# Edge linear as two 64-row matmul halves with the edge bias folded into gathered node rows

A Trainium2 kernel in raw Bass, reviewed for correctness before it was run.

## The reference

~~~python
import numpy as np
import jax
import jax.numpy as jnp
def _softmax(x, axis=-1):
    return jax.nn.softmax(x, axis=axis)
def _gelu(x):
    return jax.nn.gelu(x, approximate=True)
def _silu(x):
    return jax.nn.silu(x)
def _sigmoid(x):
    return jax.nn.sigmoid(x)
def _layernorm(x, axis=-1, eps=1e-05):
    m = jnp.mean(x, axis=axis, keepdims=True)
    v = jnp.var(x, axis=axis, keepdims=True)
    return (x - m) / jnp.sqrt(v + eps)
def _scatter_add(tgt, idx, src, axis=0):
    return tgt.at[idx].add(src)
def _segment_sum(src, seg, n):
    return jax.ops.segment_sum(src, seg, n)
kernel_name = 'mk_gnn_resnorm_d1_gnn_r8_3713f8'
def setup_inputs(seed: int=0):
    np.random.seed(seed)
    _w = jnp.asarray
    def _rec_inputs():
        import jax
        import jax.numpy as jnp
        _gk = jax.random.key(seed)
        x = -0.000202 + 1 * jax.random.normal(jax.random.fold_in(_gk, 1), (6250, 128), jnp.float32)
        src = jax.random.randint(jax.random.fold_in(_gk, 2), (200000,), 0, 6250, jnp.int32)
        dst = jnp.minimum((6250 * jax.random.uniform(jax.random.fold_in(_gk, 3), (200000,)) ** 2.0).astype(jnp.int32), 49999)
        _o = jnp.argsort(dst, stable=True)
        src = src[_o]
        dst = dst[_o]
        edge_attr_64 = -7.08334e-05 + 0.999895 * jax.random.normal(jax.random.fold_in(_gk, 11), (200000, 64), jnp.float32)
        return (x, src, dst, edge_attr_64)
    x, src, dst, edge_attr_64 = _rec_inputs()
    def _L0_gnn_setup():
        import jax, jax.numpy as jnp
        import numpy as np
        N = 6250
        E = 75000
        HID = 128
        EDIM = 64
        BN_EPS = 1e-05
        key = jax.random.key(seed)
        ks = jax.random.split(key, 10)
        s = 1.0 / np.sqrt(HID)
        se = 1.0 / np.sqrt(EDIM)
        return {'x': jax.random.normal(ks[0], (N, HID), jnp.float32), 'edge_attr': jax.random.normal(ks[1], (E, EDIM), jnp.float32), 'We': jax.random.uniform(ks[2], (EDIM, HID), jnp.float32, -se, se), 'be': jnp.zeros((HID,), jnp.float32), 'W1': jax.random.uniform(ks[3], (HID, HID), jnp.float32, -s, s), 'b1': jnp.zeros((HID,), jnp.float32), 'W2': jax.random.uniform(ks[4], (HID, HID), jnp.float32, -s, s), 'b2': jnp.zeros((HID,), jnp.float32), 'gamma': jnp.ones((HID,), jnp.float32), 'beta': jnp.zeros((HID,), jnp.float32), 'eps': jnp.zeros((), jnp.float32), 'edge_index': jax.random.randint(ks[5], (2, E), 0, N, jnp.int32)}
    _L0_gnn_all = _L0_gnn_setup()
    _L0_gnn_in = {k: v for k, v in _L0_gnn_all.items() if k in ('We', 'be', 'W1', 'b1', 'W2', 'b2', 'gamma', 'beta', 'eps')}
    del _L0_gnn_all
    return {'x': x, 'src': src, 'dst': dst, 'edge_attr_64': edge_attr_64, 'L0_gnn_We': _L0_gnn_in['We'], 'L0_gnn_be': _L0_gnn_in['be'], 'L0_gnn_W1': _L0_gnn_in['W1'], 'L0_gnn_b1': _L0_gnn_in['b1'], 'L0_gnn_W2': _L0_gnn_in['W2'], 'L0_gnn_b2': _L0_gnn_in['b2'], 'L0_gnn_gamma': _L0_gnn_in['gamma'], 'L0_gnn_beta': _L0_gnn_in['beta'], 'L0_gnn_eps': _L0_gnn_in['eps']}
def reference(x, src, dst, edge_attr_64, L0_gnn_We, L0_gnn_be, L0_gnn_W1, L0_gnn_b1, L0_gnn_W2, L0_gnn_b2, L0_gnn_gamma, L0_gnn_beta, L0_gnn_eps):
    import jax
    import jax.numpy as jnp
    def _L0_gnn_ref(x, edge_attr, We, be, W1, b1, W2, b2, gamma, beta, eps, edge_index):
        import jax, jax.numpy as jnp
        import numpy as np
        N = 6250
        E = 75000
        HID = 128
        EDIM = 64
        BN_EPS = 1e-05
        src, dst = (edge_index[0], edge_index[1])
        msg = jax.nn.relu(x[src] + edge_attr @ We + be)
        aggr = jax.ops.segment_sum(msg, dst, num_segments=N)
        h = (1.0 + eps) * x + aggr
        h = jax.nn.relu(h @ W1 + b1) @ W2 + b2
        mu = jnp.mean(h, axis=0)
        var = jnp.var(h, axis=0)
        h = (h - mu) * jax.lax.rsqrt(var + BN_EPS) * gamma + beta
        return jax.nn.relu(h) + x
    edge_index = jnp.stack([src, dst])
    x = _layernorm(x + _L0_gnn_ref(x, edge_attr_64, L0_gnn_We, L0_gnn_be, L0_gnn_W1, L0_gnn_b1, L0_gnn_W2, L0_gnn_b2, L0_gnn_gamma, L0_gnn_beta, L0_gnn_eps, edge_index), axis=-1)
    return x
_drawn_inputs = setup_inputs
def setup_inputs(seed=0):
    import zlib
    import numpy as np
    out = dict(_drawn_inputs(seed))
    spreads = {'L0_gnn_be': (0.0, 0.1),
     'L0_gnn_b1': (0.0, 2.0),
     'L0_gnn_b2': (0.0, 2.0),
     'L0_gnn_gamma': (1.0, 0.2),
     'L0_gnn_beta': (0.0, 0.1)}
    factors = {}
    for name, (base, spread) in spreads.items():
        noise = np.random.default_rng([zlib.crc32(name.encode()), seed]).standard_normal(out[name].shape)
        drawn = base * np.exp(spread * noise) if base else spread * noise
        out[name] = jnp.asarray(drawn.astype(out[name].dtype))
    for name, factor in factors.items():
        out[name] = (out[name] * factor).astype(out[name].dtype)
    return out
~~~

## The kernel before

This version passed the check below.

Parts that the change does not touch are left out, as marked.

~~~python
import concourse.bass as bass
from concourse import mybir
from contextlib import ExitStack
def gine_layer_kernel(
    nc: bass.Bass,
    x: bass.AP,
    xt: bass.AP,
    src_loop: bass.AP,
    src_row: bass.AP,
    src_col: bass.AP,
    dst_tiles: bass.AP,
    dst_last: bass.AP,
    eat: bass.AP,
    we: bass.AP,
    be: bass.AP,
    w1: bass.AP,
    b1: bass.AP,
    w2: bass.AP,
    b2: bass.AP,
    gamma: bass.AP,
    beta: bass.AP,
    eps: bass.AP,
    out: bass.AP,
):
# ... lines 25 to 28 left out
    ALU = mybir.AluOpType
    ACT = mybir.ActivationFunctionType
    AX = mybir.AxisListType
    P = 128
    N, HID = x.shape
    EDIM, E = eat.shape
    K = EDIM + 1
    EPS = 1e-5
    GROUP = 4
    WIN = 64
    SPAN = src_loop.shape[2] // GROUP
    PARTS = 2
    SLOTS = SPAN * PARTS
    TILES = SPAN * GROUP
    ITERS = src_loop.shape[0] // PARTS
    FULL = E // P
    REST = E - FULL * P
    GE = GROUP * P
    LOOPED = ITERS * SLOTS
    LASTT = FULL - LOOPED * GROUP
    GROUPS = LOOPED + 1
    LASTG = LOOPED
    assert 0 <= LASTT < GROUP and REST > 0
    NBLK = -(-N // P)
    BANKW = 512
    GBLK = -(-GROUPS // P)
    START = 1
    PIECE = -(-NBLK // 4)
    PIECES = [(b, min(PIECE, NBLK - b)) for b in range(0, NBLK, PIECE)]
    NQ = len(PIECES)
    SORTED = (3, 6, 9)
    STEPS = (((0, 1), ()), ((2, 3), ()), ((4, 5), ()), ((6, 7), ()), ((8, 9), ()), ((10, 11), ()),
             ((12, 13), ()), ((14, 15), ()), ((16, 17), ()), ((18, 19), (20,)))
    NS = len(SORTED)
    HALF = 2
    EDGES = HALF * P
    CAP = 32
    NPAIR = -(-NBLK // 2)
    PAIRS = 4
    NTILE = -(-NPAIR // PAIRS)
    ROTATE = 2
    LEAD = 2
    NSTEP = NS * NTILE
    FIRST = tuple(q for k in range(NS) for q in range(SLOTS) if k * NTILE in STEPS[q][0])
    GAP = tuple((FIRST[k] - FIRST[k - 1]) % SLOTS for k in range(NS))
    LOWT = 3
    LOWP = LOWT * PAIRS
    assert len(FIRST) == NS and (NPAIR - LOWP) * CAP <= 416
    FAR = 8192.0
    AHEAD = 1
    CH = 484
    EARLY = 12
    EARLY_N = EARLY * CH
    TAIL = (N - EARLY_N) // 4 * 2
    CHUNKS = [(c * CH, CH) for c in range(EARLY)] + [(EARLY_N, TAIL), (EARLY_N + TAIL, N - EARLY_N - TAIL)]
    BATCHES = [(0, 4), (4, 8), (12, 8), (20, 8), (28, 8), (36, 8), (44, 5)]
    BY_ACT = 4
    assert BATCHES[-1][0] + BATCHES[-1][1] == NBLK and N < FAR and EDGES <= 2 * P
    BANK = BANKW
    WALL = -(-N // BANK)
    SPLIT = [(0, 7), (7, WALL)]
    ctx = ExitStack()
    with ctx:
        def sb(name, shape, dt=fp32):
            return ctx.enter_context(nc.sbuf_tensor(name, shape, dt))
        def sem(name):
            return ctx.enter_context(nc.semaphore(name))
        accT = sb("accT", [HID, N + WIN])
        xT = sb("xT", [HID, N])
        ea = [sb(f"ea{h}", [K, TILES * P]) for h in range(PARTS)]
        xg = sb("xg", [P, SLOTS, GROUP, HID])
        msg = sb("msg", [P, 2, GROUP, HID])
        hot = sb("hot", [P, 2, GROUP, WIN])
        idxb = [sb(f"idxb{h}", [P, TILES], i32) for h in range(PARTS)]
        idx_last = sb("idx_last", [P, GROUP], i32)
        rel = sb("rel", [P, FULL + 1])
        base = sb("base", [P, GROUPS])
# ... lines 106 to 109 left out
        flagf = sb("flagf", [1, 4])
        iota_i = sb("iota_i", [P, P], i32)
        ident = sb("ident", [P, P])
        epsc = sb("epsc", [P, 2])
        ones = sb("ones", [P, P])
        wea = sb("wea", [K, HID])
        w1s = sb("w1s", [HID, HID])
        w2s = sb("w2s", [HID, HID])
        par = sb("par", [HID, 5])
        b1s, b2s, gms, bts, eps1 = (par[:, j:j + 1] for j in range(5))
        x3 = sb("x3", [P, NBLK, 3, HID], bf16)
        node = sb("node", [P, NBLK], i32)
        tri = sb("tri", [P, P], bf16)
# ... lines 123 to 160 left out
        SETS = [(halves, 4096), (halves, 4096 + SEL1 + SEL2), (spare, 4800)][0:NS]
# ... lines 162 to 172 left out
        ps = ctx.enter_context(nc.psum_tensor("ps", [P, 8, BANK], fp32))
        iota = ps[:, 6, 0:WIN]
        nodes = ps[:, 6, WIN:WIN + NBLK]
        cum = ps[:, 4, 416:416 + HALF * NPAIR].rearrange("p (t b) -> p t b", t=HALF)
        low_at = ps[0:NPAIR, 4, 468:468 + CAP]
        slot_at = ps[:, 4, 0:EDGES]
        found = ps[:, 5, 0:EDGES].rearrange("p (t n) -> p t n", t=HALF)
        def low_of_pairs(a, b):
            return ps[:, 4, 0:(b - a) * CAP]
        def ps_lin(k):
            return ps[:, k, :].rearrange("p (t n) -> p t n", t=GROUP)
        def ps_win():
            return ps[:, 2, 0:WIN]
        def ps_rows(p):
            return ps[:, (3, 7)[p % ROTATE], 0:3 * HID]
        s_xrow = sem("s_xrow")
        s_part = [sem("s_hi"), sem("s_mid")]
        s_rest = [sem("s_rest"), sem("s_least")]
        s_src = sem("s_src")
        s_own = sem("s_own")
        s_oh = sem("s_oh")
        s_cum = sem("s_cum")
        s_rank = sem("s_rank")
# ... lines 196 to 246 left out
        s_var = sem("s_var")
        s_lsd = sem("s_lsd")
        s_inv = sem("s_inv")
        s_shift = sem("s_shift")
        s_y = [sem(f"s_y{n}") for n in range(len(BATCHES))]
        s_out = sem("s_out")
        block = ctx.enter_context(nc.Block())
        def wait_apart(eng, semaphore, value):
            eng.wait_ge(semaphore, value)
            eng.sem_inc(s_apart, 1)
        LAST = [(j, P) for j in range(LASTT)] + [(LASTT, REST)]
        LAST_E0 = LASTG * GE
        def spans(i):
            return not isinstance(i, int) or START <= i < ITERS - AHEAD
        def special(i, g):
            return g in SORTED and spans(i)
# ... lines 263 to 269 left out
        def starting(i, g, x):
            j, q = frame(i, g, x)
            return [(j, k) for k in range(NS) if FIRST[k] == q and spans(j)]
        def steps(i, g, x, part):
            j, q = frame(i, g, x)
            return [(j, p) for p in STEPS[q][part] if spans(j)]
# ... lines 276 to 305 left out
        LATE = (ITERS - AHEAD) * SLOTS - 2
# ... lines 307 to 310 left out
        def shared(n):
            return (0, 0, 4, 0, 4, 4, 1)[n]
        def zt(b, rows):
            return ps[0:rows, b // 4 % 8, b % 4 * P:(b % 4 + 1) * P]
        @block.sync
        def _(sp):
            def load_idx(i, h):
                sp.dma_start(idxb[h][:, :], src_loop[PARTS * i + h]).then_inc(s_idx[h], 16)
            def load_ea(i, h):
                sp.dma_start(ea[h][0:EDIM, :], eat[:, bass.ds((PARTS * i + h) * (TILES * P), TILES * P)])\
                  .then_inc(s_ea[h], 16)
            sp.dma_start(idxb[0][:, :], src_loop[0]).then_inc(s_idx[0], 16)
            sp.dma_start(dsti[:, 0:FULL], dst_tiles).then_inc(s_dst, 16)
            sp.dma_start(dsti[0:REST, FULL:FULL + 1], dst_last).then_inc(s_dst, 16)
            sp.dma_start(ea[0][0:EDIM, :], eat[:, 0:TILES * P]).then_inc(s_ea[0], 16)
            load_idx(0, 1)
            load_ea(0, 1)
            for j, r in LAST:
                e0 = LAST_E0 + j * P
                sp.dma_start(idx_last[0:r, j:j + 1], src_col[e0:e0 + r, :]).then_inc(s_last, 16)
            sp.dma_start(src_all.rearrange("p (s t) -> p s t", t=TILES), src_loop.rearrange("s p t -> p s t"))\
              .then_inc(s_src, 16)
            def iteration(i):
                if isinstance(i, int) and i == 0:
                    return
                for h in range(PARTS):
                    for g in range(h * SPAN, (h + 1) * SPAN):
                        wait_apart(sp, s_xg[g], before(i, g))
                    load_idx(i, h)
                    wait_apart(sp, s_lin, (i - 1) * SLOTS + (h + 1) * SPAN)
                    load_ea(i, h)
            run(sp, iteration)
            sp.wait_ge(s_lin, (ITERS - 1) * SLOTS + SPAN)
            sp.dma_start(ea[0][0:EDIM, 0:E - LAST_E0], eat[:, LAST_E0:E]).then_inc(s_ea[0], 16)
            sp.wait_ge(s_flag, 1)
            general = sp.value_load(flag[0:1, 0:1], min_val=0, max_val=1)
            with sp.If(general > 0):
                def tile(t, r, n):
                    wait_apart(sp, g_sum, n * len(SPLIT))
                    sp.dma_start(g_idx[0:r, :], src_col[bass.ds(t * P, r), :]).then_inc(g_load, 16)
                    sp.dma_start(g_ea[0:EDIM, 0:r], eat[:, bass.ds(t * P, r)]).then_inc(g_load, 16)
                sp.dma_start(g_idx[0:P, :], src_col[0:P, :]).then_inc(g_load, 16)
                sp.dma_start(g_ea[0:EDIM, 0:P], eat[:, 0:P]).then_inc(g_load, 16)
                with sp.Fori(1, FULL) as t:
                    tile(t, P, t)
                tile(FULL, REST, FULL)
            for n, (b0, nb) in enumerate(BATCHES):
                sp.wait_ge(s_y[n], 1 + (shared(n) > 0))
                whole = nb if (b0 + nb) * P <= N else nb - 1
                sp.dma_start(out[b0 * P:(b0 + whole) * P, :].rearrange("(b p) h -> p b h", p=P),
                             y[:, b0:b0 + whole, :]).then_inc(s_out, 16)
                if whole < nb:
                    rows = N - (b0 + whole) * P
                    sp.dma_start(out[(b0 + whole) * P:N, :], y[0:rows, b0 + whole, :]).then_inc(s_out, 16)
            sp.wait_ge(s_out, 16 * (len(BATCHES) + (N % P > 0)))
        @block.gpsimd
        def _(pool):
            pool.memset(ident[:, :], 0.0).then_inc(s_const, 1)
            pool.iota(iota_i[:, :], pattern=[[1, P]], base=0, channel_multiplier=0).then_inc(s_const, 1)
            pool.iota(node[:, :], pattern=[[P, NBLK]], base=0, channel_multiplier=1).then_inc(s_const, 1)
            pool.wait_ge(s_const, 3)
            pool.affine_select(out=ident[:, :], in_=ident[:, :], compare_op=ALU.not_equal, fill=1.0,
                               base=0, pattern=[[-1, P]], channel_multiplier=1).then_inc(s_const, 1)
            def gather(slot, j, rows, index, done):
                pool.indirect_dma_start(
                    out=xg[0:rows, slot, j, :], out_offset=None, in_=x,
                    in_offset=bass.IndirectOffsetOnAxis(ap=index, axis=0)).then_inc(done, 16)
            def iteration(i):
                for g in range(SLOTS):
                    h, at = divmod(g * GROUP, TILES)
                    if at == 0:
                        wait_apart(pool, s_idx[h], (i + 1) * 16)
                    if not isinstance(i, int) or i:
                        wait_apart(pool, s_pre, (i - 1) * SLOTS + g + 1)
                    for j in range(GROUP - HALF * special(i, g)):
                        gather(g, j, P, idxb[h][:, at + j:at + j + 1], s_xg[g])
            run(pool, iteration)
            pool.wait_ge(s_last, 16 * len(LAST))
            pool.wait_ge(s_pre, (ITERS - 1) * SLOTS + 1)
            for j, r in LAST:
                gather(0, j, r, idx_last[0:r, j:j + 1], s_xg[0])
            pool.wait_ge(s_flag, 1)
            general = pool.value_load(flag[0:1, 0:1], min_val=0, max_val=1)
            with pool.If(general > 0):
                pool.wait_ge(s_h2[0], EARLY)
                pool.iota(iota_all[:, 0:N].bitcast(i32), pattern=[[1, N]], base=0, channel_multiplier=0)\
                    .then_inc(g_const, 1)
                def tile(r, n):
                    wait_apart(pool, g_load, (n + 1) * 32)
                    pool.indirect_dma_start(
                        out=g_xg[0:r, :], out_offset=None, in_=x,
                        in_offset=bass.IndirectOffsetOnAxis(ap=g_idx[0:r, :], axis=0)).then_inc(g_gat, 16)
                with pool.Fori(0, FULL) as t:
                    tile(P, t)
                tile(REST, FULL)
            pool.wait_ge(s_bn, 2)
            for n in range(BY_ACT, len(BATCHES)):
                b0, nb = BATCHES[n]
                a, b = b0 * P, min(N, (b0 + nb) * P)
                pool.tensor_scalar(accT[:, a:b], h2[:, a:b], bn_scale, bn_shift, ALU.mult, ALU.add)\
                    .then_inc(s_lift, 1)
                pool.wait_ge(s_lift, n - BY_ACT + 1)
                pool.tensor_scalar_max(accT[:, a:b], accT[:, a:b], 0.0).then_inc(s_relu[1], 1)
        @block.scalar
        def _(act):
            act.wait_ge(s_pro, 1)
            act.activation(epsc[:, 1:2], epsc[:, 0:1], ACT.Sqrt)
            act.dma_start(wea[0:EDIM, :], we).then_inc(s_we, 16)
            act.dma_start(wea[EDIM:K, :], be).then_inc(s_we, 16)
            act.dma_start(eps1, eps.partition_broadcast(P)).then_inc(s_we, 16)
            act.dma_start(xT[:, :], xt).then_inc(s_xt, 16)
            for j, v in enumerate((b1, b2, gamma, beta)):
                act.dma_start(par[:, j:j + 1], v).then_inc(s_small, 16)
            act.dma_start(w1s[:, :], w1).then_inc(s_small, 16)
            act.dma_start(w2s[:, :], w2).then_inc(s_small, 16)
            whole = N // P
            act.wait_ge(s_pro, 2)
            act.dma_start(xrow[:, 0:whole, :], x[0:whole * P, :].rearrange("(b p) h -> p b h", p=P))\
               .then_inc(s_xrow, 16)
            act.dma_start(xrow[0:N - whole * P, whole, :], x[whole * P:N, :]).then_inc(s_xrow, 16)
            act.wait_ge(s_xt, 16)
            act.wait_ge(s_pro, 3)
            act.activation(accT[:, 0:N], xT[:, :], ACT.Copy, scale=eps_plus1).then_inc(s_init, 1)
            act.activation(xT[:, :], xT[:, :], ACT.Copy, scale=2.0).then_inc(s_x2, 1)
            def hidden(c, z):
# ... lines 436 to 438 left out
                w = CHUNKS[c][1]
                act.activation(h1[:, c % 2, 0:w], ps[:, bank1(c), 0:w], ACT.Relu, bias=b1s).then_inc(s_h1[z], 1)
            def second(c, z):
                act.wait_ge(s_m2[z], c + 1)
                c0, w = CHUNKS[c]
                act.activation(h2[:, c0:c0 + w], ps[:, bank2(c), 0:w], ACT.Identity, bias=b2s)\
                   .then_inc(s_h2[z], 1)
            def part(q, which):
                if which:
                    act.wait_ge(s_rest[0], q + 1)
                else:
                    act.wait_ge(s_xrow, 32)
                a, b = PIECES[q][0], sum(PIECES[q])
                act.activation(x3[:, a:b, which, :], xrow[:, a:b, :], ACT.Copy).then_inc(s_part[which], 1)
            def keep_slots(j, k):
                b = batch(j, k)
                act.wait_ge(s_slot, b + 1)
                if not isinstance(b, int) or b:
                    act.wait_ge(s_sel2, 2 * b)
                act.activation(slotS[:, :], slot_at, ACT.Copy).then_inc(s_slotS, 1)
# ... lines 459 to 466 left out
            def take(j, p):
                act.wait_ge(s_join, at_step(j, p) + 1)
                act.activation(xg[:, SORTED[p // NTILE], GROUP - HALF:GROUP, :], found, ACT.Copy).then_inc(s_took, 1)
            def keep(i, g):
                for part in range(2):
# ... lines 472 to 478 left out
            def iteration(i):
                for g in range(SLOTS):
                    n = i * SLOTS + g
                    k = g % 2
                    keep(i, g)
                    act.wait_ge(s_pre, n + 1)
                    act.activation(msg[:, k, :, :], msg[:, k, :, :], ACT.Relu).then_inc(s_msg, 1)
                    if isinstance(i, int) and i == START - 1 and g < 2 * NQ:
                        part(g // 2, g % 2)
                    for j, b in starting(i, g, 3):
                        keep_slots(j, b)
                    for c in early(i, g):
                        if c == 0:
                            act.wait_ge(s_small, 16 * 6)
                        hidden(c, 0)
# ... lines 494 to 499 left out
            second(EARLY - 1, 0)
            act.wait_ge(s_pre, LASTG + 1)
            k = LASTG % 2
            act.activation(msg[:, k, 0:LASTT, :], msg[:, k, 0:LASTT, :], ACT.Relu).then_inc(s_msg, 1)
            act.activation(msg[0:REST, k, LASTT, :], msg[0:REST, k, LASTT, :], ACT.Relu).then_inc(s_msg, 1)
            with act.If(redo > 0):
                act.wait_ge(s_st, EARLY)
# ... lines 507 to 522 left out
            def deviation(n):
                b0, nb = BATCHES[n]
                act.wait_ge(s_var, n + 1)
                act.activation(ln[:, DEV, b0:b0 + nb], ln[:, VAR, b0:b0 + nb], ACT.Sqrt, bias=epsc[:, 0:1],
                               scale=1.0 / HID).then_inc(s_lsd, 1)
            normed(0)
            normed(1)
# ... lines 530 to 543 left out
        def _(dve):
            done = [0]
            def step(ins):
                done[0] += 1
                ins.then_inc(s_pro, 1)
                dve.wait_ge(s_pro, done[0])
            step(dve.memset(epsc[:, 0:1], EPS))
            step(dve.memset(xrow[:, NBLK - 1, :], 0.0))
            for h in range(2):
                dve.memset(ea[h][EDIM:K, :], 1.0)
            dve.wait_ge(s_we, 16 * 3)
            step(dve.tensor_scalar_add(eps_plus1, eps1, 1.0))
            dve.memset(accT[:, N:N + WIN], 0.0).then_inc(s_init, 1)
            dve.memset(ones[:, :], 1.0)
            dve.memset(lnst[:, NBLK - 1, :], 0.0)
            dve.memset(leastT[:, :], 0.0)
            dve.wait_ge(s_dst, 32)
            step(dve.memset(least[:, LASTG:GROUPS], float(N)))
            dve.tensor_copy(rel[0:REST, FULL:FULL + 1], dsti[0:REST, FULL:FULL + 1])
            step(dve.tensor_copy(rel[:, 0:FULL], dsti[:, 0:FULL]))
# ... lines 564 to 617 left out
            dve.nop().then_inc(s_tr, 1)
            def one_hot(n, k, first):
                if not first:
                    dve.wait_ge(s_win, n - 1)
                t0 = n * GROUP
                dve.tensor_tensor(
                    hot[:, k, :, :],
                    rel[:, bass.ds(t0, GROUP)].unsqueeze(2).to_broadcast([P, GROUP, WIN]),
                    iota.unsqueeze(1).to_broadcast([P, GROUP, WIN]), ALU.is_equal).then_inc(s_hot, 1)
            def add_x(i, g, n, first):
                dve.wait_ge(s_lin, n + 1)
                dve.wait_ge(s_xg[g], gathered(i, g))
                if special(i, g):
                    dve.wait_ge(s_took, batch(i, SORTED.index(g)) + 1)
                dve.tensor_tensor(msg[:, g % 2, :, :], ps_lin(g % 2), xg[:, g, :, :], ALU.add).then_inc(s_pre, 1)
            def first_tile(j, k):
                return (j * SLOTS + SORTED[k]) * GROUP + (GROUP - HALF)
            def pairs_of(j, k):
                t0 = first_tile(j, k)
                b = batch(j, k)
                if not isinstance(b, int) or b:
                    dve.wait_ge(s_slot, b)
                dve.tensor_tensor(oh[:, :, :], start_of[:, bass.ds(t0, HALF)].unsqueeze(2).to_broadcast([P, HALF, NPAIR]),
                                  starts[:, :].unsqueeze(1).to_broadcast([P, HALF, NPAIR]), ALU.is_equal)\
                   .then_inc(s_oh, 1)
            def ranks(j, b):
# ... lines 644 to 650 left out
                dve.wait_ge(s_own, k * 3 + 1)
                dve.tensor_reduce(rank[:, :], prod[:, :, :], AX.X, ALU.add).then_inc(s_own, 1)
                dve.wait_ge(s_own, k * 3 + 2)
                dve.tensor_tensor(slot[:, :], rank[:, :], start_of[:, bass.ds(t0, HALF)], ALU.add)
# ... lines 655 to 661 left out
            def spread_lows(j, k):
# ... lines 663 to 667 left out
                dve.tensor_tensor(lows[:, :, :], low_at.unsqueeze(1).to_broadcast([NPAIR, NPAIR, CAP]),
                                  ident[0:NPAIR, 0:NPAIR].unsqueeze(2).to_broadcast([NPAIR, NPAIR, CAP]), ALU.mult)\
                   .then_inc(s_lows, 1)
            def select(j, k, part):
                b = batch(j, k)
                p0, p1 = ((0, LOWP), (LOWP, NPAIR))[part]
                t0, t1 = ((0, LOWT), (LOWT, NTILE))[part]
                if not isinstance(j, int) or j > START:
                    dve.wait_ge(s_join, at_step(j - 1, k * NTILE + t1 - 1) + 1)
                dve.wait_ge(s_low, 2 * b + part + 1)
                dve.tensor_tensor(sel1[k][:, p0:p1, :, :],
                                  low_of_pairs(p0, p1).rearrange("p (b r) -> p b r", r=CAP).unsqueeze(2)
                                  .to_broadcast([P, p1 - p0, 2, CAP]),
                                  nodeu[:, :, :].unsqueeze(1).to_broadcast([P, p1 - p0, 2, CAP]), ALU.is_equal)\
                   .then_inc(s_sel1, 1)
                dve.wait_ge(s_slotS, b + 1)
                dve.tensor_tensor(sel2[k][:, t0:t1, :], slotS[:, :].unsqueeze(1).to_broadcast([P, t1 - t0, EDGES]),
                                  nodes[:, t0:t1].unsqueeze(2).to_broadcast([P, t1 - t0, EDGES]), ALU.is_equal)\
                   .then_inc(s_sel2, 1)
            def remains(q, which):
                a, b = PIECES[q][0], sum(PIECES[q])
                dve.wait_ge(s_part[which], q + 1)
                to = xrow[:, a:b, :] if which == 0 else x3[:, a:b, 2, :]
                dve.tensor_tensor(to, xrow[:, a:b, :], x3[:, a:b, which, :], ALU.subtract)\
                   .then_inc(s_rest[which], 1)
            def add_window(n, first=False, at=None):
                if at is None:
                    at = dve.value_load(basei[0:1, bass.ds(n, 1)], min_val=0, max_val=N - 1)
                dve.wait_ge(s_win, n + 1)
                if not first:
                    dve.wait_ge(s_acc, n)
                dve.tensor_tensor(accT[:, bass.ds(at, WIN)], accT[:, bass.ds(at, WIN)], ps_win(), ALU.add)\
                   .then_inc(s_acc, 1)
            held = []
            def add_before(n, g, first, at):
                if not first or g >= 2:
                    if first and g == 2:
                        dve.wait_ge(s_init, 2)
                    add_window(n - 2, first and g == 2, at)
            def iteration(i):
# ... lines 708 to 713 left out
                for g in range(SLOTS):
                    n = i * SLOTS + g
                    if special(i, g):
                        dve.wait_ge(s_rel, batch(i, SORTED.index(g)) + 1)
                    one_hot(n, g % 2, first and g < 2)
                    closing = isinstance(i, int) and i == ITERS - 1
# ... lines 720 to 736 left out
                    if isinstance(i, int) and i == START - 1:
                        if g == 0:
                            constants()
                        if g == 6:
                            dve.wait_ge(s_rest[1], 2)
                            dve.memset(rows3[:, NTILE - 1, :, :], 0.0).then_inc(s_clear, 1)
                        if g == 1:
                            split_sources()
                        if g % 2 == 0 and g < 2 * NQ:
                            remains(g // 2, 0)
                        if g % 2 and g >= 3:
                            remains((g - 3) // 2, 1)
                    for c in early(i, g):
                        if c >= 2:
                            stats(c - 2, 0)
                    if isinstance(i, int) and i == ITERS - 1:
                        if g == 0:
                            excess()
# ... lines 755 to 766 left out
            for j, r in LAST:
                last = dve.tensor_scalar(hot[0:r, k, j, :], iota[0:r, :], rel[0:r, LOOPED * GROUP + j:LOOPED * GROUP + j + 1],
                                         None, ALU.is_equal)
            last.then_inc(s_hot, 1)
            dve.wait_ge(s_lin, n + 1)
            dve.wait_ge(s_xg[0], gathered(ITERS - 1, 0) + 16 * len(LAST))
            for j, r in LAST:
                last = dve.tensor_tensor(msg[0:r, k, j, :], ps_lin(k)[0:r, j, :], xg[0:r, 0, j, :], ALU.add)
            last.then_inc(s_pre, 1)
            add_window(n - 2)
            add_window(n - 1)
            add_window(n)
            stats(EARLY - 2, 0)
            stats(EARLY - 1, 0)
            with dve.If(general > 0):
                dve.wait_ge(s_acc, GROUPS)
                dve.memset(g_ea[EDIM:K, :], 1.0).then_inc(g_const, 1)
                dve.wait_ge(g_const, 2)
                dve.tensor_copy(iota_all[:, 0:N], iota_all[:, 0:N].bitcast(i32)).then_inc(g_const, 1)
                dve.wait_ge(g_const, 3)
                STEPS = 10
                def tile(t, g, r, n):
# ... lines 789 to 798 left out
                    dve.tensor_scalar(g_dst[0:r, 1:2], g_far[0:r, 1:2], base[0:r, bass.ds(g, 1)], 1.0,
                                      ALU.add, ALU.add).then_inc(g_vec, 1)
                    wait(4)
                    dve.tensor_tensor(g_dst[0:r, 2:3], g_dst[0:r, 0:1], g_dst[0:r, 1:2], ALU.mult).then_inc(g_vec, 1)
# ... lines 803 to 807 left out
                    dve.wait_ge(g_gat, (n + 1) * 16)
                    dve.tensor_tensor(g_msg[0:r, :], ps[0:r, 7, 0:HID], g_xg[0:r, :], ALU.add).then_inc(g_vec, 1)
                    wait(7)
                    dve.tensor_scalar_max(g_msg[0:r, :], g_msg[0:r, :], 0.0).then_inc(g_vec, 1)
                    for m, (a, b) in enumerate(SPLIT):
                        dve.wait_ge(g_sum, n * len(SPLIT) + m + 1)
                        c0, c1 = a * BANK, min(N, b * BANK)
                        dve.tensor_tensor(accT[:, c0:c1], accT[:, c0:c1],
# ... lines 816 to 829 left out
            for c in range(EARLY, len(CHUNKS)):
                stats(c, 0)
            dve.wait_ge(s_st, len(CHUNKS))
            done[0] = len(CHUNKS)
            def stat(ins):
                done[0] += 1
                ins.then_inc(s_st, 1)
                dve.wait_ge(s_st, done[0])
            dve.bn_aggr(bn[:, 0:2], bnst[:, :, :].rearrange("p a b -> p (a b)")).then_inc(s_bn, 1)
            dve.wait_ge(s_bn, 1)
# ... lines 840 to 844 left out
            for n in range(len(BATCHES) + 1):
# ... lines 846 to 856 left out
                if n < len(BATCHES):
# ... lines 858 to 861 left out
                    dve.tensor_tensor(m, me, mo, ALU.add)
                    dve.tensor_tensor(v, qe, qo, ALU.add).then_inc(s_stat, 1)
                if n:
                    dve.wait_ge(s_inv, n)
# ... lines 866 to 868 left out
                if n < len(BATCHES):
# ... lines 870 to 872 left out
                    dve.wait_ge(s_stat, 3 * n + 3)
                    dve.tensor_tensor(v, v, u, ALU.add).then_inc(s_var, 1)
                if n and shared(n - 1):
                    dve.wait_ge(s_shift, n)
# ... lines 877 to 882 left out
        def _(pe):
# ... lines 884 to 889 left out
            pe.wait_ge(s_tr, 3)
            for b in range(GBLK):
                w = min(P, GROUPS - b * P)
                last = pe.matmul(ps[:, 4, b * P:b * P + w], ones[:, :], diag[:, b, 0:w], start=True, stop=True)
            last.then_inc(s_tr, 1)
            pe.wait_ge(s_tr, 5)
            pe.wait_ge(s_we, 16 * 3)
            def linear(h, at, k, tiles):
                for j, r in tiles:
                    last = pe.matmul(ps_lin(k)[0:r, j, :], ea[h][:, (at + j) * P:(at + j) * P + r], wea[:, :],
                                     start=True, stop=True)
                last.then_inc(s_lin, 1)
            def window(k, tiles):
                for j, r in tiles:
                    last = pe.matmul(ps_win(), msg[0:r, k, j, :], hot[0:r, k, j, :],
                                     start=(j == 0), stop=(j == len(tiles) - 1))
                last.then_inc(s_win, 1)
            ALL = [(j, P) for j in range(GROUP)]
            def window_of(n, k, first):
                pe.wait_ge(s_msg, n + 1)
                pe.wait_ge(s_hot, n + 1)
                if not first:
                    pe.wait_ge(s_acc, n)
                window(k, ALL)
            def count(j, k):
                b = batch(j, k)
# ... lines 916 to 919 left out
                pe.matmul(cum[:, 1, :], onesb[:, :], oh[:, 0, :], start=True, stop=False)
                pe.matmul(cum[:, 1, :], tri[:, :], oh[:, 1, :], start=False, stop=True).then_inc(s_cum, 1)
            def place(j, k):
                b = batch(j, k)
# ... lines 924 to 931 left out
                last.then_inc(s_slot, 1)
            def share_lows(j, k, part):
                b = batch(j, k)
                if part:
# ... lines 936 to 939 left out
                pe.matmul(low_of_pairs(p0, p1), onesb[0:NPAIR, :], lows[:, p0:p1, :].rearrange("p b r -> p (b r)"),
                          start=True, stop=True).then_inc(s_low, 1)
            def pick(j, p):
                (k, t), n = divmod(p, NTILE), at_step(j, p)
                if t in (0, LOWT):
                    pe.wait_ge(s_sel1, 2 * batch(j, k) + 1 + (t > 0))
                if isinstance(j, int) and j == START:
                    pe.wait_ge(s_rest[1], min(NQ, max(2, -(-2 * PAIRS * (t + 1) // PIECE))))
                if not isinstance(n, int) or n >= ROTATE:
                    pe.wait_ge(s_rows, n if p == 0 and NSTEP % ROTATE else n - ROTATE + 1)
                for u in range(2):
                    for c in range(PAIRS):
# ... lines 952 to 957 left out
            def join(j, p):
# ... lines 959 to 972 left out
                last.then_inc(s_join, 1)
            def gather(i, g, part):
                for j, p in steps(i, g, 0, part):
                    pick(j, p)
# ... lines 977 to 979 left out
                            join(j, p)
            held = []
            def iteration(i):
                first = isinstance(i, int) and i == 0
                for g in range(SLOTS):
                    n = i * SLOTS + g
                    h, at = divmod(g * GROUP, TILES)
                    if at == 0:
                        pe.wait_ge(s_ea[h], (i + 1) * 16)
                    if not first or g >= 2:
                        pe.wait_ge(s_pre, n - 1)
                    linear(h, at, g % 2, ALL)
                    gather(i, g, 0)
                    for c in early(i, g):
                        if c == 0:
                            pe.wait_ge(s_small, 16 * 6)
                        pe.wait_ge(s_acc, n - 2)
                        first_product(c, 0)
                        if c:
                            second_product(c - 1, 0)
# ... lines 1000 to 1010 left out
                    if isinstance(i, int) and i == ITERS - 1 and g == 1:
                        pe.wait_ge(s_tr, 6)
                        pe.transpose(ps[0:1, 7, 0:P], over[:, 0:1], ident[:, :]).then_inc(s_tr, 1)
                    if flags_at(i, g):
                        held.extend(flags(pe))
            def first_product(c, z):
                c0, w = CHUNKS[c]
                if c:
                    pe.wait_ge(s_h1[z], min(c, EARLY))
                pe.matmul(ps[:, bank1(c), 0:w], w1s[:, :], accT[:, c0:c0 + w], start=True, stop=True)\
                  .then_inc(s_m1[z], 1)
            def second_product(c, z):
                w = CHUNKS[c][1]
                pe.wait_ge(s_h1[z], c + 1)
                if c:
                    pe.wait_ge(s_h2[z], min(c, EARLY))
                pe.matmul(ps[:, bank2(c), 0:w], w2s[:, :], h1[:, c % 2, 0:w], start=True, stop=True)\
                  .then_inc(s_m2[z], 1)
            run(pe, iteration)
            general, redo = held
            pe.wait_ge(s_ea[0], (ITERS + 1) * 16)
            pe.wait_ge(s_pre, LASTG - 1)
            linear(0, 0, LASTG % 2, LAST)
            window_of(LASTG - 1, (LASTG - 1) % 2, False)
            second_product(EARLY - 1, 0)
            pe.wait_ge(s_msg, LASTG + 2)
            pe.wait_ge(s_hot, LASTG + 1)
            pe.wait_ge(s_acc, LASTG)
            window(LASTG % 2, LAST)
            with pe.If(general > 0):
                pe.wait_ge(g_const, 3)
                pe.wait_ge(s_h2[0], EARLY)
                STEPS = 10
                def tile(r, n, first):
                    pe.wait_ge(g_load, (n + 1) * 32)
                    if not first:
                        pe.wait_ge(g_vec, n * STEPS)
                    pe.matmul(ps[0:r, 7, 0:HID], g_ea[:, 0:r], wea[:, :], start=True, stop=True).then_inc(g_lin, 1)
                    pe.wait_ge(g_vec, n * STEPS + 8)
                    for m, (a, b) in enumerate(SPLIT):
# ... lines 1051 to 1074 left out
            second_product(len(CHUNKS) - 1, 0)
            def rows(n, second):
                b0, nb = BATCHES[n]
                for b in range(b0, b0 + nb):
# ... lines 1079 to 1091 left out
            for n in range(3):
                x_rows(n)
            pe.wait_ge(s_h2[0], len(CHUNKS))
            x_rows(3)
            for n in range(len(BATCHES)):
                if n < BY_ACT:
                    pe.wait_ge(s_relu[0], n + 1)
                else:
                    pe.wait_ge(s_relu[1], n - BY_ACT + 1)
                rows(n, True).then_inc(s_zt, 1)
                if 4 <= n + 1 < len(BATCHES):
                    x_rows(n + 1)
def kernel(**inputs):
# ... lines 1105 to 1108 left out
    P, TILES, PARTS = 128, 20, 2
    a = {k: _np.asarray(v) for k, v in inputs.items()}
    x, src, dst, ea = a["x"], a["src"], a["dst"], a["edge_attr_64"]
    E = src.shape[0]
# ... lines 1113 to 1136 left out
    for name, v in data.items():
        v = _np.ascontiguousarray(v)
        arrays[f"in_{name}"] = v
        args.append(nc.dram_tensor(f"in_{name}", v.shape, _mybir.dt.from_np(v.dtype), kind="ExternalInput").ap())
    args.append(nc.dram_tensor("out", x.shape, _mybir.dt.float32, kind="ExternalOutput").ap())
# ... lines 1142 to 1145 left out
~~~

## The change

The edge projection had a contraction of 65 rows, the last carrying the bias. The change drops that row and stacks two edge tiles on partitions 0-63 and 64-127, so that matmuls on the two row halves can overlap, each half writing its own PSUM bank. The edge bias moves into the node rows: `xrow` is lifted by `be`, stored to an internal DRAM tensor `xb`, and gathered from there after the first iteration. The first iteration still gathers from `x` and adds `beb` on VectorE.

~~~diff
--- before.py
+++ after.py
@@ -94,9 +94,9 @@
         def sem(name):
             return ctx.enter_context(nc.semaphore(name))
         accT = sb("accT", [HID, N + WIN])
         xT = sb("xT", [HID, N])
-        ea = [sb(f"ea{h}", [K, TILES * P]) for h in range(PARTS)]
+        ea = [sb(f"ea{h}", [P, SPAN, 2 * P]) for h in range(PARTS)]
         xg = sb("xg", [P, SLOTS, GROUP, HID])
         msg = sb("msg", [P, 2, GROUP, HID])
         hot = sb("hot", [P, 2, GROUP, WIN])
         idxb = [sb(f"idxb{h}", [P, TILES], i32) for h in range(PARTS)]
@@ -112,8 +112,10 @@
         ident = sb("ident", [P, P])
         epsc = sb("epsc", [P, 2])
         ones = sb("ones", [P, P])
         wea = sb("wea", [K, HID])
+        we2 = sb("we2", [2 * EDIM, HID])
+        beb = sb("beb", [P, HID])
         w1s = sb("w1s", [HID, HID])
         w2s = sb("w2s", [HID, HID])
         par = sb("par", [HID, 5])
         b1s, b2s, gms, bts, eps1 = (par[:, j:j + 1] for j in range(5))
@@ -178,15 +180,19 @@
         slot_at = ps[:, 4, 0:EDGES]
         found = ps[:, 5, 0:EDGES].rearrange("p (t n) -> p t n", t=HALF)
         def low_of_pairs(a, b):
             return ps[:, 4, 0:(b - a) * CAP]
-        def ps_lin(k):
-            return ps[:, k, :].rearrange("p (t n) -> p t n", t=GROUP)
+        def ps_lin(j):
+            return ps[:, j // 2, j % 2 * HID:(j % 2 + 1) * HID]
+        lin_all = ps[:, 0:2, 0:2 * HID]
         def ps_win():
             return ps[:, 2, 0:WIN]
         def ps_rows(p):
             return ps[:, (3, 7)[p % ROTATE], 0:3 * HID]
         s_xrow = sem("s_xrow")
+        s_lifted = sem("s_lifted")
+        s_xb = [sem(f"s_xb{q}") for q in range(NQ)]
+        s_unbiased = sem("s_unbiased")
         s_part = [sem("s_hi"), sem("s_mid")]
         s_rest = [sem("s_rest"), sem("s_least")]
         s_src = sem("s_src")
         s_own = sem("s_own")
@@ -249,8 +255,11 @@
         s_inv = sem("s_inv")
         s_shift = sem("s_shift")
         s_y = [sem(f"s_y{n}") for n in range(len(BATCHES))]
         s_out = sem("s_out")
+        xb = nc.dram_tensor("xb", [N, HID], fp32, kind="Internal").ap()
+        def stores(q):
+            return 16 * (1 + (q == NQ - 1 and N % P > 0))
         block = ctx.enter_context(nc.Block())
         def wait_apart(eng, semaphore, value):
             eng.wait_ge(semaphore, value)
             eng.sem_inc(s_apart, 1)
@@ -316,23 +325,35 @@
         def _(sp):
             def load_idx(i, h):
                 sp.dma_start(idxb[h][:, :], src_loop[PARTS * i + h]).then_inc(s_idx[h], 16)
             def load_ea(i, h):
-                sp.dma_start(ea[h][0:EDIM, :], eat[:, bass.ds((PARTS * i + h) * (TILES * P), TILES * P)])\
-                  .then_inc(s_ea[h], 16)
+                span = eat[:, bass.ds((PARTS * i + h) * (TILES * P), TILES * P)]\
+                    .rearrange("k (g c e) -> c k g e", c=2, e=2 * P)
+                for c in range(2):
+                    sp.dma_start(ea[h][c * EDIM:(c + 1) * EDIM, :, :], span[c]).then_inc(s_ea[h], 16)
             sp.dma_start(idxb[0][:, :], src_loop[0]).then_inc(s_idx[0], 16)
             sp.dma_start(dsti[:, 0:FULL], dst_tiles).then_inc(s_dst, 16)
             sp.dma_start(dsti[0:REST, FULL:FULL + 1], dst_last).then_inc(s_dst, 16)
-            sp.dma_start(ea[0][0:EDIM, :], eat[:, 0:TILES * P]).then_inc(s_ea[0], 16)
+            load_ea(0, 0)
             load_idx(0, 1)
             load_ea(0, 1)
             for j, r in LAST:
                 e0 = LAST_E0 + j * P
                 sp.dma_start(idx_last[0:r, j:j + 1], src_col[e0:e0 + r, :]).then_inc(s_last, 16)
             sp.dma_start(src_all.rearrange("p (s t) -> p s t", t=TILES), src_loop.rearrange("s p t -> p s t"))\
               .then_inc(s_src, 16)
+            def keep_lifted(q):
+                a, b = PIECES[q][0], sum(PIECES[q])
+                whole = min(b, N // P)
+                sp.wait_ge(s_lifted, q + 1)
+                sp.dma_start(xb[a * P:whole * P, :].rearrange("(b p) h -> p b h", p=P), xrow[:, a:whole, :])\
+                  .then_inc(s_xb[q], 16)
+                if whole < b:
+                    sp.dma_start(xb[whole * P:N, :], xrow[0:N - whole * P, whole, :]).then_inc(s_xb[q], 16)
             def iteration(i):
                 if isinstance(i, int) and i == 0:
+                    for q in range(NQ):
+                        keep_lifted(q)
                     return
                 for h in range(PARTS):
                     for g in range(h * SPAN, (h + 1) * SPAN):
                         wait_apart(sp, s_xg[g], before(i, g))
@@ -340,9 +361,10 @@
                     wait_apart(sp, s_lin, (i - 1) * SLOTS + (h + 1) * SPAN)
                     load_ea(i, h)
             run(sp, iteration)
             sp.wait_ge(s_lin, (ITERS - 1) * SLOTS + SPAN)
-            sp.dma_start(ea[0][0:EDIM, 0:E - LAST_E0], eat[:, LAST_E0:E]).then_inc(s_ea[0], 16)
+            sp.dma_start(ea[0][0:EDIM, 0, :], eat[:, LAST_E0:LAST_E0 + 2 * P]).then_inc(s_ea[0], 16)
+            sp.dma_start(ea[0][EDIM:2 * EDIM, 0, 0:E - LAST_E0 - 2 * P], eat[:, LAST_E0 + 2 * P:E]).then_inc(s_ea[0], 16)
             sp.wait_ge(s_flag, 1)
             general = sp.value_load(flag[0:1, 0:1], min_val=0, max_val=1)
             with sp.If(general > 0):
                 def tile(t, r, n):
@@ -370,26 +392,30 @@
             pool.iota(node[:, :], pattern=[[P, NBLK]], base=0, channel_multiplier=1).then_inc(s_const, 1)
             pool.wait_ge(s_const, 3)
             pool.affine_select(out=ident[:, :], in_=ident[:, :], compare_op=ALU.not_equal, fill=1.0,
                                base=0, pattern=[[-1, P]], channel_multiplier=1).then_inc(s_const, 1)
-            def gather(slot, j, rows, index, done):
+            def gather(slot, j, rows, index, done, of):
                 pool.indirect_dma_start(
-                    out=xg[0:rows, slot, j, :], out_offset=None, in_=x,
+                    out=xg[0:rows, slot, j, :], out_offset=None, in_=of,
                     in_offset=bass.IndirectOffsetOnAxis(ap=index, axis=0)).then_inc(done, 16)
             def iteration(i):
+                if isinstance(i, int) and i == 1:
+                    for q in range(NQ):
+                        pool.wait_ge(s_xb[q], stores(q))
                 for g in range(SLOTS):
                     h, at = divmod(g * GROUP, TILES)
                     if at == 0:
                         wait_apart(pool, s_idx[h], (i + 1) * 16)
                     if not isinstance(i, int) or i:
                         wait_apart(pool, s_pre, (i - 1) * SLOTS + g + 1)
                     for j in range(GROUP - HALF * special(i, g)):
-                        gather(g, j, P, idxb[h][:, at + j:at + j + 1], s_xg[g])
+                        gather(g, j, P, idxb[h][:, at + j:at + j + 1], s_xg[g],
+                               x if isinstance(i, int) and i == 0 else xb)
             run(pool, iteration)
             pool.wait_ge(s_last, 16 * len(LAST))
             pool.wait_ge(s_pre, (ITERS - 1) * SLOTS + 1)
             for j, r in LAST:
-                gather(0, j, r, idx_last[0:r, j:j + 1], s_xg[0])
+                gather(0, j, r, idx_last[0:r, j:j + 1], s_xg[0], xb)
             pool.wait_ge(s_flag, 1)
             general = pool.value_load(flag[0:1, 0:1], min_val=0, max_val=1)
             with pool.If(general > 0):
                 pool.wait_ge(s_h2[0], EARLY)
@@ -417,8 +443,11 @@
             act.activation(epsc[:, 1:2], epsc[:, 0:1], ACT.Sqrt)
             act.dma_start(wea[0:EDIM, :], we).then_inc(s_we, 16)
             act.dma_start(wea[EDIM:K, :], be).then_inc(s_we, 16)
             act.dma_start(eps1, eps.partition_broadcast(P)).then_inc(s_we, 16)
+            for c in range(2):
+                act.dma_start(we2[c * EDIM:(c + 1) * EDIM, :], we).then_inc(s_we, 16)
+            act.dma_start(beb[:, :], be.partition_broadcast(P)).then_inc(s_we, 16)
             act.dma_start(xT[:, :], xt).then_inc(s_xt, 16)
             for j, v in enumerate((b1, b2, gamma, beta)):
                 act.dma_start(par[:, j:j + 1], v).then_inc(s_small, 16)
             act.dma_start(w1s[:, :], w1).then_inc(s_small, 16)
@@ -446,9 +475,9 @@
             def part(q, which):
                 if which:
                     act.wait_ge(s_rest[0], q + 1)
                 else:
-                    act.wait_ge(s_xrow, 32)
+                    act.wait_ge(s_lifted, q + 1)
                 a, b = PIECES[q][0], sum(PIECES[q])
                 act.activation(x3[:, a:b, which, :], xrow[:, a:b, :], ACT.Copy).then_inc(s_part[which], 1)
             def keep_slots(j, k):
                 b = batch(j, k)
@@ -482,10 +511,10 @@
                     k = g % 2
                     keep(i, g)
                     act.wait_ge(s_pre, n + 1)
                     act.activation(msg[:, k, :, :], msg[:, k, :, :], ACT.Relu).then_inc(s_msg, 1)
-                    if isinstance(i, int) and i == START - 1 and g < 2 * NQ:
-                        part(g // 2, g % 2)
+                    if isinstance(i, int) and i == START - 1 and 1 <= g <= 2 * NQ:
+                        part((g - 1) // 2, (g - 1) % 2)
                     for j, b in starting(i, g, 3):
                         keep_slots(j, b)
                     for c in early(i, g):
                         if c == 0:
@@ -548,11 +577,9 @@
                 ins.then_inc(s_pro, 1)
                 dve.wait_ge(s_pro, done[0])
             step(dve.memset(epsc[:, 0:1], EPS))
             step(dve.memset(xrow[:, NBLK - 1, :], 0.0))
-            for h in range(2):
-                dve.memset(ea[h][EDIM:K, :], 1.0)
-            dve.wait_ge(s_we, 16 * 3)
+            dve.wait_ge(s_we, 16 * 6)
             step(dve.tensor_scalar_add(eps_plus1, eps1, 1.0))
             dve.memset(accT[:, N:N + WIN], 0.0).then_inc(s_init, 1)
             dve.memset(ones[:, :], 1.0)
             dve.memset(lnst[:, NBLK - 1, :], 0.0)
@@ -628,9 +655,16 @@
                 dve.wait_ge(s_lin, n + 1)
                 dve.wait_ge(s_xg[g], gathered(i, g))
                 if special(i, g):
                     dve.wait_ge(s_took, batch(i, SORTED.index(g)) + 1)
-                dve.tensor_tensor(msg[:, g % 2, :, :], ps_lin(g % 2), xg[:, g, :, :], ALU.add).then_inc(s_pre, 1)
+                to = msg[:, g % 2, :, :]
+                both = to.rearrange("p (b t) h -> p b (t h)", b=2)
+                add = dve.tensor_tensor(both, lin_all, xg[:, g, :, :].rearrange("p (b t) h -> p b (t h)", b=2), ALU.add)
+                if isinstance(i, int) and i == 0:
+                    add.then_inc(s_unbiased, 1)
+                    dve.wait_ge(s_unbiased, n + 1)
+                    add = dve.tensor_tensor(to, to, beb[:, :].unsqueeze(1).to_broadcast([P, GROUP, HID]), ALU.add)
+                add.then_inc(s_pre, 1)
             def first_tile(j, k):
                 return (j * SLOTS + SORTED[k]) * GROUP + (GROUP - HALF)
             def pairs_of(j, k):
                 t0 = first_tile(j, k)
@@ -683,11 +717,18 @@
                 dve.wait_ge(s_slotS, b + 1)
                 dve.tensor_tensor(sel2[k][:, t0:t1, :], slotS[:, :].unsqueeze(1).to_broadcast([P, t1 - t0, EDGES]),
                                   nodes[:, t0:t1].unsqueeze(2).to_broadcast([P, t1 - t0, EDGES]), ALU.is_equal)\
                    .then_inc(s_sel2, 1)
+            def lift(q):
+                a, b = PIECES[q][0], sum(PIECES[q])
+                dve.wait_ge(s_xrow, 32)
+                dve.tensor_tensor(xrow[:, a:b, :], xrow[:, a:b, :],
+                                  beb[:, :].unsqueeze(1).to_broadcast([P, b - a, HID]), ALU.add).then_inc(s_lifted, 1)
             def remains(q, which):
                 a, b = PIECES[q][0], sum(PIECES[q])
                 dve.wait_ge(s_part[which], q + 1)
+                if which == 0:
+                    dve.wait_ge(s_xb[q], stores(q))
                 to = xrow[:, a:b, :] if which == 0 else x3[:, a:b, 2, :]
                 dve.tensor_tensor(to, xrow[:, a:b, :], x3[:, a:b, which, :], ALU.subtract)\
                    .then_inc(s_rest[which], 1)
             def add_window(n, first=False, at=None):
@@ -741,10 +782,13 @@
                             dve.wait_ge(s_rest[1], 2)
                             dve.memset(rows3[:, NTILE - 1, :, :], 0.0).then_inc(s_clear, 1)
                         if g == 1:
                             split_sources()
-                        if g % 2 == 0 and g < 2 * NQ:
-                            remains(g // 2, 0)
+                        if 2 * g < NQ:
+                            lift(2 * g)
+                            lift(2 * g + 1)
+                        if g % 2 == 0 and 2 <= g <= 2 * NQ:
+                            remains(g // 2 - 1, 0)
                         if g % 2 and g >= 3:
                             remains((g - 3) // 2, 1)
                     for c in early(i, g):
                         if c >= 2:
@@ -770,9 +814,9 @@
             last.then_inc(s_hot, 1)
             dve.wait_ge(s_lin, n + 1)
             dve.wait_ge(s_xg[0], gathered(ITERS - 1, 0) + 16 * len(LAST))
             for j, r in LAST:
-                last = dve.tensor_tensor(msg[0:r, k, j, :], ps_lin(k)[0:r, j, :], xg[0:r, 0, j, :], ALU.add)
+                last = dve.tensor_tensor(msg[0:r, k, j, :], ps_lin(j)[0:r, :], xg[0:r, 0, j, :], ALU.add)
             last.then_inc(s_pre, 1)
             add_window(n - 2)
             add_window(n - 1)
             add_window(n)
@@ -892,20 +936,20 @@
                 w = min(P, GROUPS - b * P)
                 last = pe.matmul(ps[:, 4, b * P:b * P + w], ones[:, :], diag[:, b, 0:w], start=True, stop=True)
             last.then_inc(s_tr, 1)
             pe.wait_ge(s_tr, 5)
-            pe.wait_ge(s_we, 16 * 3)
-            def linear(h, at, k, tiles):
+            pe.wait_ge(s_we, 16 * 6)
+            def linear(h, s, tiles):
                 for j, r in tiles:
-                    last = pe.matmul(ps_lin(k)[0:r, j, :], ea[h][:, (at + j) * P:(at + j) * P + r], wea[:, :],
-                                     start=True, stop=True)
+                    rows, at = slice(j // 2 * EDIM, (j // 2 + 1) * EDIM), j % 2 * P
+                    last = pe.matmul(ps_lin(j)[0:r, :], ea[h][rows, s, at:at + r], we2[rows, :], start=True, stop=True)
                 last.then_inc(s_lin, 1)
             def window(k, tiles):
-                for j, r in tiles:
+                for m, (j, r) in enumerate(tiles):
                     last = pe.matmul(ps_win(), msg[0:r, k, j, :], hot[0:r, k, j, :],
-                                     start=(j == 0), stop=(j == len(tiles) - 1))
+                                     start=(m == 0), stop=(m == len(tiles) - 1))
                 last.then_inc(s_win, 1)
-            ALL = [(j, P) for j in range(GROUP)]
+            ALL = [(j, P) for j in (0, 2, 1, 3)]
             def window_of(n, k, first):
                 pe.wait_ge(s_msg, n + 1)
                 pe.wait_ge(s_hot, n + 1)
                 if not first:
@@ -982,15 +1026,15 @@
             def iteration(i):
                 first = isinstance(i, int) and i == 0
                 for g in range(SLOTS):
                     n = i * SLOTS + g
-                    h, at = divmod(g * GROUP, TILES)
-                    if at == 0:
-                        pe.wait_ge(s_ea[h], (i + 1) * 16)
-                    if not first or g >= 2:
-                        pe.wait_ge(s_pre, n - 1)
-                    linear(h, at, g % 2, ALL)
+                    h, s = divmod(g, SPAN)
                     gather(i, g, 0)
+                    if s == 0:
+                        pe.wait_ge(s_ea[h], (i + 1) * 32)
+                    if not first or g >= 1:
+                        pe.wait_ge(s_pre, n)
+                    linear(h, s, ALL)
                     for c in early(i, g):
                         if c == 0:
                             pe.wait_ge(s_small, 16 * 6)
                         pe.wait_ge(s_acc, n - 2)
@@ -1027,11 +1071,11 @@
                 pe.matmul(ps[:, bank2(c), 0:w], w2s[:, :], h1[:, c % 2, 0:w], start=True, stop=True)\
                   .then_inc(s_m2[z], 1)
             run(pe, iteration)
             general, redo = held
-            pe.wait_ge(s_ea[0], (ITERS + 1) * 16)
-            pe.wait_ge(s_pre, LASTG - 1)
-            linear(0, 0, LASTG % 2, LAST)
+            pe.wait_ge(s_ea[0], (ITERS + 1) * 32)
+            pe.wait_ge(s_pre, LASTG)
+            linear(0, 0, LAST)
             window_of(LASTG - 1, (LASTG - 1) % 2, False)
             second_product(EARLY - 1, 0)
             pe.wait_ge(s_msg, LASTG + 2)
             pe.wait_ge(s_hot, LASTG + 1)
~~~

## The check

The check is the build for the chip, then a run in the instruction-level simulator with its race detector on. The run must end, and the outputs must be finite and agree with the reference within bounds. The ways it can end:

A. it passes
B. a data race: two accesses to the same memory (SBUF, PSUM or DRAM) that nothing orders, a PSUM bank conflict among them
C. a semaphore race: a wait that different increments can meet, or an increment or clear that is not ordered with a wait and can change what the wait sees
D. deadlock or hang: instructions wait on each other for ever, whether the build finds the cycle, the simulator stops, or the run times out
E. NaN or inf turns up in an output or on the way
F. wrong values: finite, but they differ from the reference by more than the check allows
G. a read of memory that was never written or still holds another tile's data, or an access out of bounds
H. the build refuses the kernel: no space, an operand or instruction that the hardware rules do not allow, or a check of the builder such as low-precision accumulation
I. the chip stops the program with an error

## The review, before the run

Sizes: E=200000 gives FULL=1562, REST=64, SLOTS=10, ITERS=39, LASTT=2, LASTG=390, LAST_E0=199680. NBLK=49 and PIECE=13, so NQ=4.

**PSUM banks 0 and 1.** `ps_lin(j)` puts j=0,1 in bank 0 and j=2,3 in bank 1. Row half `j // 2` follows the same split, so the two row tiles never share a bank. The Trainium skill's PSUM page says that two row tiles writing one bank collide; this layout avoids it. The product is now single-buffered. PE waits `s_pre >= n` before `linear`, and `s_pre` rises only after `add_x(n-1)` has read `lin_all`. In iteration 0 the PSUM-reading add signals `s_unbiased`, and the in-place bias add that follows raises `s_pre`. Safe.

**Layout.** `"k (g c e) -> c k g e"` with e=256 sends edges 0-255 of each group to partitions 0-63 and the rest to 64-127. This matches `rows` and `at` in `linear`. `lin_all` as [P,2,256] matches `xg` regrouped by `(b t)`. The tail loads 256+64 columns, and j=2 reads `ea[0][64:128, 0, 0:64]`. `window` now sets start and stop by position, which the order (0,2,1,3) needs.

**Counts.** `s_we` has six DMAs, and both shown waits are 96. `s_ea` gets 32 per load; the waits are `(i + 1) * 32` and finally 1280, which equals 39 loads plus the tail. `s_xb[3]` gets two stores (9 whole blocks, then 106 rows), and `stores(3)` is 32. A reload of `ea` is issued only after `s_lin` covers the previous use, so increments of different trips do not mix.

**xrow and xb.** The order is DMA in (`s_xrow`), `lift` (`s_lifted`), then the SP store and the ACT high part, which both only read. `remains(q, 0)` overwrites `xrow` after `s_part[0]` and `s_xb[q]`. Pool waits for all four `s_xb` before iteration 1 and then reads `xb`. That wait needs `run` to pass 1 as an int. `run` is hidden, but the START cases in `pick` and `select` suggest that iteration 1 is unrolled.

**Bias counted once.** Iteration 0 uses `x` plus `beb`; later and last gathers use `xb`; the sorted slots use `x3` built from the lifted `xrow`. The general path keeps `wea` with its bias row and `x`. The final residual appears to come from `xT`, which is not lifted. Padding rows of `xrow` become `be`, are finite and are never selected.

**Iteration 0 schedule.** `lift` runs in DVE slots 0 and 1. ACT `part(q,0)` and `part(q,1)` run in slots 2q+1 and 2q+2. DVE `remains(q,0)` and `remains(q,1)` run in slots 2q+2 and 2q+3. Each wait is met by an earlier slot or by work that does not depend on the waiter. SP needs only `s_lifted` up to 4, reached in slot 1.

**Least trusted: `gather(i, g, 0)` now stands before `linear`.** A pick must not wait for DVE work that follows `add_x(n)` in its own slot, or the engines lock. `LEAD = 2` suggests that the pick frame starts at slot 8. Then t=0 needs `s_rest[1] >= 2` (done in slot 5). At slot 9, t=3 needs 3 (done in slot 7). At slot 10, t=4 needs 4 (done in slot 9). All come earlier. `s_sel1` should also come earlier, since preparation runs ahead (`starting(i, g, 3)`), though its exact slot is hidden. ACT's `keep` precedes its `s_pre` wait, so joins do not depend on `linear(n)`.

**Build.** SBUF use falls: each `ea` shrinks from 10240 to 5120 bytes per partition, while `we2` and `beb` add 512 each. Operands start at partitions 0 and 64 on both sides, as row tiling requires. `be.partition_broadcast(P)` depends on a host shape that is not shown; this is the main build doubt.

**Numerics.** fp32 throughout, and x+be is split into three bf16 parts as before.

A 72%, B 5%, C 3%, D 8%, E 1%, F 3%, G 1%, H 6%, I 1%

Forecast: A

## The result

The version passed the check. It also gave the right result on a Trainium2 chip.

## Which parts matter

Each of these was run through the same check:

- the change without its part at lines 421 to 554 (from `act.dma_start(xT[:, :], xt).then_inc(s_xt, 16)`) of the kernel before: failed with a data race ("RaceCondition: Single-core race (core 0) / WRITE(ea0) without proper synchronization with prior op WRITE(ea0) which is DVE instruction #3, but this WRITE is only synchronized with DVE instructions through #0. The current op is SDMA packets on HWDGE queue of SP (qSPDynamicHW) engines 0,1,2,3,4,5,6,7,8,9,10,11,12,13,14,15 (#4 on engine 0). / Prior Instruction I-1744 : DVE Memset wait:S[s_pro]>=2 out=[dt.float32@ea0_set+81920:[[1280, 1], [1, 1280]]] mode=Const constant=1065353216 ")
- the change without its part at lines 774 to 1033 (from `last = dve.tensor_tensor(msg[0:r, k, j, :], ps_lin(k)[0:r, j, :], xg[0`) of the kernel before: was refused by the build ("IndexError: too many indices for AP: access pattern is 2-dimensional, but 3 were indexed /   line 1186, in kernel: gine_layer_kernel(nc, *args) /   line 572, in gine_layer_kernel: @block.vector")

## Why

The full change passed the check and gave the right result on a chip. The two runs with a part left out decide two of the places below. The rest is read from the code.

**Row 64 of `ea`.** Before, the loads wrote `ea[h][0:EDIM, :]` and VectorE set row 64 to one, so the two never overlapped. Now `load_ea` also writes `ea[h][c * EDIM:(c + 1) * EDIM, :, :]`, which for c=1 is partitions 64 to 127. The change deletes `dve.memset(ea[h][EDIM:K, :], 1.0)`. The run that kept it failed with the reported `WRITE(ea0) without proper synchronization`. The offset 81920 there is 64 × 1280, which is row 64. That run stopped at its first fault, so it says nothing of its other missing pieces.

**One product buffer in PSUM.** `lin_all` covers banks 0 and 1 for every group. PE now waits `pe.wait_ge(s_pre, n)` before `linear`, so the add of group n-1 has read both banks. Keeping the old `n - 1` would let matmuls write under that read (not run). In iteration 0, `s_pre` is raised only by the second add, the one with `beb`. ScalarE's Relu therefore sees the biased `msg`.

**Shape of `ps_lin`.** It now returns a two-dimensional view. The run without the part for lines 774 to 1033 kept `ps_lin(k)[0:r, j, :]` and was refused with an `IndexError`. It shows only that this caller must change too. It does not test the new waits or the matmul order.

**Counts.** Each load of `ea` is two DMAs, so trip i waits for `(i + 1) * 32`. The final wait is 40 × 32 = 1280, which is 39 loads plus the two tail DMAs. Six DMAs raise `s_we`, and the waits are 96. Leaving 48 there could be met before `we2` or `beb` had landed (not run).

**Reload of `ea`.** SP reloads a half after `s_lin`, which only the last matmul of a group raises. The Trainium skill's TensorE page says matmuls complete in program order, so the last one covers both row halves.

**`xrow` and `xb`.** VectorE lifts pieces 0 and 1 in slot 0, and 2 and 3 in slot 1. SP stores each after `s_lifted`, and ScalarE's first part only reads. `remains(q, 0)` overwrites the piece after `s_part[0]` and `dve.wait_ge(s_xb[q], stores(q))`. Without that last wait the overwrite could meet the store's read (not run). Any source row may lie in any piece, so Pool waits for all four before iteration 1. The last piece is 9 whole blocks plus 106 rows, which is two stores, and `stores(3)` is 32.

**Bias once.** Iteration 0 gathers `x` and adds `beb`. Later gathers and the tail read `xb` and add nothing. The last two tiles of each sorted slot use `x3`, built from the lifted `xrow`.

**Not settled.** The runs do not single out the move of `gather(i, g, 0)` ahead of `linear`. The full version ended, so no cycle formed, but the deciding waits are partly in lines left out. No run shows whether the `general` branch was taken. That Pool's wait is built needs `run` to pass 1 as an integer. A pass under the race detector fits that, but the line is not printed.

## On a chip

Nothing printed says whether the simulator models two row halves of the array running at once, and the Trainium skill's PSUM page says row tiles that write one bank and quadrant collide or give silently wrong sums. The code gives each half its own bank, and the chip run gave the right result. Nothing shown tells how many runs that was, or measures the overlap.

## The review in hindsight

The forecast was right. The steps that carried it were the wait `s_pre >= n` for the single product buffer, the counts 96 and 1280, and the order of lift, store, split and overwrite on `xrow`. The doubt about `be.partition_broadcast(P)` was closed by the build.

Two real flaws remain. The review never mentions the deleted `dve.memset(ea[h][EDIM:K, :], 1.0)`. The run that kept it raced, so this deletion is one of the things the pass depends on. Comparing the new rows written by `load_ea` with every other writer of `ea` would have shown it.

The review also says "`window` now sets start and stop by position, which the order (0,2,1,3) needs." That is wrong. With that order the old tests `j == 0` and `j == len(tiles) - 1` already pick the first and the last matmul, and the tail list (0,1,2) agrees as well. The new form is more general, but the result does not depend on it.

## What to carry to other kernels

When a load grows over rows that used to hold a constant, list every other writer of the tile. An initialiser left behind on one such row was a data race here. When a view helper loses a dimension, change its callers outside the main loop too, since one stale tail access was enough for the build to refuse. Where matmuls on different row tiles may overlap, give each its own PSUM bank.
